# Transposing the rounded hidden codes of the feed-forward block by DMA instead of TensorE, for all but the last token tile

A Trainium2 kernel in raw Bass, reviewed for correctness before it was run.

## The reference

~~~python
import numpy as np
import jax
import jax.numpy as jnp
def _softmax(x, axis=-1):
    return jax.nn.softmax(x, axis=axis)
def _gelu(x):
    return jax.nn.gelu(x, approximate=True)
def _silu(x):
    return jax.nn.silu(x)
def _sigmoid(x):
    return jax.nn.sigmoid(x)
def _layernorm(x, axis=-1, eps=1e-05):
    m = jnp.mean(x, axis=axis, keepdims=True)
    v = jnp.var(x, axis=axis, keepdims=True)
    return (x - m) / jnp.sqrt(v + eps)
def _scatter_add(tgt, idx, src, axis=0):
    return tgt.at[idx].add(src)
def _segment_sum(src, seg, n):
    return jax.ops.segment_sum(src, seg, n)
kernel_name = 'mk_xattn_ffn_d1_seqx_r8_2c07eb'
def setup_inputs(seed: int=0):
    np.random.seed(seed)
    _w = jnp.asarray
    def _rec_inputs():
        import jax
        import jax.numpy as jnp
        _rk = jax.random.key(seed)
        x = 7.22e-05 + 1 * jax.random.normal(jax.random.fold_in(_rk, 1), (16, 56, 256), jnp.float32)
        _lenS = 56 - jax.random.randint(jax.random.fold_in(_rk, 7), (16,), 0, max(1, 56 // 4) + 1, jnp.int32)
        _lenS2 = 1500 - jax.random.randint(jax.random.fold_in(_rk, 8), (16,), 0, max(1, 1500 // 4) + 1, jnp.int32)
        _ctx_512P = jax.random.normal(jax.random.fold_in(_rk, 11), (16, 16, 64), jnp.float32)
        _ctx_512c = jax.random.dirichlet(jax.random.fold_in(_rk, 511), 0.3 * jnp.ones((16,), jnp.float32), (16, 1500))
        _ctx_512t = jnp.einsum('bsk,bkd->bsd', _ctx_512c, _ctx_512P)
        _ctx_512t = _ctx_512t * jax.lax.rsqrt(jnp.mean(jnp.square(_ctx_512t)) + 1e-12) * 0.953939
        ctx_512 = -0.000514642 + 1.00011 * (_ctx_512t + 0.3 * jax.random.normal(jax.random.fold_in(_rk, 611), (16, 1500, 64), jnp.float32))
        return (x, ctx_512)
    x, ctx_512 = _rec_inputs()
    def _L0_xattn_setup():
        import jax, jax.numpy as jnp
        import numpy as np
        B, S, H, NH, L = (2, 256, 256, 16, 64)
        HD = H // NH
        key = jax.random.key(seed)
        k1, k2, k3, k4, k5 = jax.random.split(key, 5)
        scale = 0.02
        return {'q': jax.random.normal(k1, (B, S, H), dtype=jnp.float32), 'latent_kv': jax.random.normal(k2, (B, S, L), dtype=jnp.float32), 'Wq': jax.random.normal(k3, (H, H), dtype=jnp.float32) * scale, 'Wkv_expand': jax.random.normal(k4, (2 * H, L), dtype=jnp.float32) * scale, 'Wout': jax.random.normal(k5, (H, H), dtype=jnp.float32) * scale}
    _L0_xattn_all = _L0_xattn_setup()
    _L0_xattn_in = {k: v for k, v in _L0_xattn_all.items() if k in ('Wq', 'Wkv_expand', 'Wout')}
    del _L0_xattn_all
    def _L0_ffn_setup():
        import jax, jax.numpy as jnp
        import numpy as np
        EPS = 1e-05
        def _quant_weight(w):
            scale = jnp.mean(jnp.abs(w)) + EPS
            wq = jnp.clip(jnp.round(w / scale), -1.0, 1.0)
            return (wq, scale)
        def _quant_act(x):
            s = jnp.max(jnp.abs(x), axis=-1, keepdims=True) / 127.0 + EPS
            xq = jnp.clip(jnp.round(x / s), -128.0, 127.0)
            return (xq, s)
        def _qlinear(x, w):
            wq, ws = _quant_weight(w)
            xq, xs = _quant_act(x)
            y = jnp.einsum('bsi,oi->bso', xq, wq)
            return y * xs * ws
        key = jax.random.key(seed)
        k1, k2, k3, k4 = jax.random.split(key, 4)
        H, I = (256, 1024)
        x = jax.random.normal(k1, (4, 512, H), dtype=jnp.float32)
        w_gate = jax.random.normal(k2, (I, H), dtype=jnp.float32) * (1.0 / np.sqrt(H))
        w_up = jax.random.normal(k3, (I, H), dtype=jnp.float32) * (1.0 / np.sqrt(H))
        w_down = jax.random.normal(k4, (H, I), dtype=jnp.float32) * (1.0 / np.sqrt(I))
        return {'x': x, 'w_gate': w_gate, 'w_up': w_up, 'w_down': w_down}
    _L0_ffn_all = _L0_ffn_setup()
    _L0_ffn_in = {k: v for k, v in _L0_ffn_all.items() if k in ('w_gate', 'w_up', 'w_down')}
    del _L0_ffn_all
    return {'x': x, 'ctx_512': ctx_512, 'L0_xattn_Wq': _L0_xattn_in['Wq'], 'L0_xattn_Wkv_expand': _L0_xattn_in['Wkv_expand'], 'L0_xattn_Wout': _L0_xattn_in['Wout'], 'L0_ffn_w_gate': _L0_ffn_in['w_gate'], 'L0_ffn_w_up': _L0_ffn_in['w_up'], 'L0_ffn_w_down': _L0_ffn_in['w_down']}
def reference(x, ctx_512, L0_xattn_Wq, L0_xattn_Wkv_expand, L0_xattn_Wout, L0_ffn_w_gate, L0_ffn_w_up, L0_ffn_w_down):
    import jax
    import jax.numpy as jnp
    def _L0_xattn_ref(q, latent_kv, Wq, Wkv_expand, Wout):
        import jax, jax.numpy as jnp
        import numpy as np
        B, S, H, NH, L = (2, 256, 256, 16, 64)
        HD = H // NH
        b, sq, _ = q.shape
        sk = latent_kv.shape[1]
        qp = q @ Wq.T
        kv = latent_kv @ Wkv_expand.T
        k, v = jnp.split(kv, 2, axis=-1)
        qh = qp.reshape(b, sq, NH, HD).transpose(0, 2, 1, 3)
        kh = k.reshape(b, sk, NH, HD).transpose(0, 2, 1, 3)
        vh = v.reshape(b, sk, NH, HD).transpose(0, 2, 1, 3)
        inv_sqrt_d = 1.0 / jnp.sqrt(jnp.float32(HD))
        scores = jnp.einsum('bhqd,bhkd->bhqk', qh, kh) * inv_sqrt_d
        causal = jnp.tril(jnp.ones((sq, sk), dtype=bool))
        scores = jnp.where(causal, scores, jnp.finfo(scores.dtype).min)
        attn = jax.nn.softmax(scores, axis=-1)
        out = jnp.einsum('bhqk,bhkd->bhqd', attn, vh)
        out = out.transpose(0, 2, 1, 3).reshape(b, sq, H)
        return out @ Wout.T
    def _L0_ffn_ref(x, w_gate, w_up, w_down):
        import jax, jax.numpy as jnp
        import numpy as np
        EPS = 1e-05
        def _quant_weight(w):
            scale = jnp.mean(jnp.abs(w)) + EPS
            wq = jnp.clip(jnp.round(w / scale), -1.0, 1.0)
            return (wq, scale)
        def _quant_act(x):
            s = jnp.max(jnp.abs(x), axis=-1, keepdims=True) / 127.0 + EPS
            xq = jnp.clip(jnp.round(x / s), -128.0, 127.0)
            return (xq, s)
        def _qlinear(x, w):
            wq, ws = _quant_weight(w)
            xq, xs = _quant_act(x)
            y = jnp.einsum('bsi,oi->bso', xq, wq)
            return y * xs * ws
        gate = jax.nn.silu(_qlinear(x, w_gate))
        up = _qlinear(x, w_up)
        return _qlinear(gate * up, w_down)
    x = x + _L0_xattn_ref(_layernorm(x, axis=-1), ctx_512, L0_xattn_Wq, L0_xattn_Wkv_expand, L0_xattn_Wout)
    x = x + _L0_ffn_ref(_layernorm(x, axis=-1), L0_ffn_w_gate, L0_ffn_w_up, L0_ffn_w_down)
    return x
_drawn_inputs = setup_inputs
def setup_inputs(seed=0):
    import zlib
    import numpy as np
    out = dict(_drawn_inputs(seed))
    spreads = {}
    factors = {'L0_xattn_Wq': 62.609}
    for name, (base, spread) in spreads.items():
        noise = np.random.default_rng([zlib.crc32(name.encode()), seed]).standard_normal(out[name].shape)
        drawn = base * np.exp(spread * noise) if base else spread * noise
        out[name] = jnp.asarray(drawn.astype(out[name].dtype))
    for name, factor in factors.items():
        out[name] = (out[name] * factor).astype(out[name].dtype)
    return out
~~~

## The kernel before

This version passed the check below.

Parts that the change does not touch are left out, as marked.

~~~python
from contextlib import ExitStack
from concourse import mybir
F32, BF16, F16 = mybir.dt.float32, mybir.dt.bfloat16, mybir.dt.float16
ALU = mybir.AluOpType
ACT = mybir.ActivationFunctionType
AX_X = mybir.AxisListType.X
P = 128
EPS = 1e-5
NEG = -3.0e38
MAGIC = 1.5 * 2.0 ** 23
CODED = MAGIC + 0x4600
NT_SLOT0 = 8
GU0 = NT_SLOT0
HT0 = GU0 + 2
DN0 = HT0 + 1
OP_SLOTS = [3, 4, 5, 6, 7, 9, 10]
AMAX_SLOTS = [4, 5, 6, 7, 8, 10, 11]
XQ_SLOTS = [6, 6, 8, 10, 11, 12, 13]
LN1_SLOTS = {-1: [1, 2, 3, 4, 5], 0: [], 1: [6], 2: [], 3: []}
ABS_SLOTS = {(0, 'scalar'): [0], (1, 'scalar'): [1], (3, 'scalar'): [2]}
MEAN_SLOTS = [1, 4, 4]
ROUND_SLOTS = [1, 2, 4, 4, 4, 6]
SIGN_SLOTS = [3, 4, 5, 5, 5, 7]
WARM_PRODUCTS = 6
WARM_MORE = {}
X_PARTS = [(0, 1), (1, 3), (3, 7)]
SYNC_LOADS = ['x0', 'ctx0', 'ctx1', 'hold0', 'x1', 'x2', 'hold1', 'f0', 'wo0', 'f1', 'f2']
ACT_LOADS = ['wkv0', 'ctx2', 'ctx3', 'wq0', 'tables']
K_FIRST, K_REST, K_ALL = (0, 1), (1, 4), (0, 4)
MISC_JOBS = {-1: [('wkvT', 0), ('ctxT', 0), ('wqT', 0), ('k', 0, (0, 1), (0, 1)), ('ctxT', 1), ('xT', 0), ('wkvT', 1), ('q', 0, 1),
# ... lines 31 to 37 left out
VECTOR_READS = [('k', 0, (0, 1), (0, 1)), ('v', 2), ('k', 0, (1, 4), (0,)), ('xT', 4), ('xT', 2), ('woT', 0), ('xT', 0)]
SUM_TILES = [5, 6]
AT_BEHIND = [3, 5, 8]
SUB_BEHIND = {0: 1, 1: 3, 2: 13, 3: 3}
WIDE = [('k', 0, K_FIRST, (0, 1)), ('k', 0, K_REST, (0,)), ('k', 0, K_REST, (1,))]
KEY_GROUPS = [[], [(0, 2), (2, 4)]]
WIDENINGS = {0: [], 1: [(1, 0, 1)], 2: [(1, 1, 0), (1, 1, 1)], 3: [(1, 0, 0)], 4: [], 5: []}
ROUNDER = [('gpsimd', 'gpsimd'), ('gpsimd', 'gpsimd'), ('gpsimd', 'gpsimd'), ('gpsimd', 'gpsimd'), ('gpsimd', 'gpsimd'),
 ('vector', 'gpsimd'), ('vector', 'vector')]
FINISHER = ['gpsimd', 'gpsimd', 'gpsimd', 'gpsimd', 'vector', 'gpsimd', 'vector']
def xattn_ffn(nc, x, ctx_512, wq, wkv, wout, w_gate, w_up, w_down, out):
    B, S, C = x.shape
    L = ctx_512.shape[2]
    I = w_gate.shape[0]
    HD = 16
    R = 3
    NB = 4
    NH = C // HD
    T = B * S
    NT = T // P
    HALVES = C // P
    NP = B // 2
    PJ = NP // 2
    Q = 64
    RH = 2
    NG4 = 4
    HV = HD + 1
    CT = RH * S
    KT = PJ * 2 * S
    VB = 4
    NC8 = I // P
    GC = 512
    NG = I // GC
    HC = GC // P
    WN = I * C
    WF = WN // P
    PIECE = 1024
    NPIECE = WF // PIECE
    SCALE = float(HD) ** -0.5
    assert T % P == 0 and S <= Q and HALVES == 2 and NG == 2 and KT <= 512 and NT == 7 and L == Q and NP == GU0
    SLOTS = DN0 + NT
    OP_AT = {s: t for t, s in enumerate(OP_SLOTS)}
    AMAX_AT = {s: t for t, s in enumerate(AMAX_SLOTS)}
    for slots in (OP_SLOTS, AMAX_SLOTS, MEAN_SLOTS, ROUND_SLOTS, SIGN_SLOTS):
        assert slots == sorted(slots)
    assert len(OP_AT) == len(AMAX_AT) == NT
    DV = 1
    assert [t for s in sorted(LN1_SLOTS) for t in LN1_SLOTS[s]] == list(range(DV, NT)) and max(LN1_SLOTS) <= OP_SLOTS[0]
    K_JOBS = [job for s in sorted(MISC_JOBS) for job in MISC_JOBS[s] if job[0] == "k"]
    Q_JOBS = [job for s in sorted(MISC_JOBS) for job in MISC_JOBS[s] if job[0] == "q"]
    misc = {s: list(MISC_JOBS.get(s, [])) for s in range(-1, SLOTS)}
    for w in range(3):
        misc[MEAN_SLOTS[w]] += [("mean", w)]
    for t in range(NT):
        misc[XQ_SLOTS[t]] += [("xqT", t)]
    def ht_halves(t):
        return [("ht", t, 0), ("ht", t, 1)] if t == NT - 1 else [("ht", t, None)]
    misc_no = {job: n for n, job in enumerate(misc[-1])}
    for s in range(SLOTS):
        at_jobs = [("aT", s - 2)] if 0 <= s - 2 < NP - 1 else []
        tr_jobs = [("tr", s - 1, 0), ("tr", s - 1, 1)] if 0 <= s - 1 < NP else []
        op_jobs = [("op", OP_AT[s])] if s in OP_AT else []
        pv_jobs = [("pv", s - 1)] if 0 <= s - 1 < NP else []
        ht_jobs = ht_halves(s - HT0) if 0 <= s - HT0 < NT else []
        dn_jobs = [("dn", s - DN0)] if 0 <= s - DN0 < NT else []
        at_last = [("aT", NP - 1)] if s == NP else []
        first_jobs = tr_jobs + at_jobs if s in AT_BEHIND else at_jobs + tr_jobs
        last_jobs = dn_jobs + ht_jobs if s == HT0 + NT - 1 else ht_jobs + dn_jobs
        for job in first_jobs + misc[s] + op_jobs + pv_jobs + at_last + last_jobs:
            misc_no[job] = len(misc_no)
    def reader(job):
        return "vector" if job in VECTOR_READS else "scalar"
    with ExitStack() as ctx:
        def sb(name, shape, dt=F32):
            return ctx.enter_context(nc.sbuf_tensor(name, shape, dt))
        def sem(name):
            return ctx.enter_context(nc.semaphore(name))
# ... lines 115 to 136 left out
        ident = sb("ident", [P, P])
        ident_h = sb("ident_h", [P, P], F16)
        sel = sb("sel", [P, Q], BF16)
        causal = sb("causal", [P, S], BF16)
# ... lines 141 to 154 left out
        amax = sb("amax", [P, 2, NT])
        s_tok = sb("s_tok", [P, 2, NT])
        r_tok = sb("r_tok", [P, 2, NT])
        s_out = sb("s_out", [P, 3, NT])
        asum = sb("asum", [P, 3])
        w_scale = sb("w_scale", [P, 3])
        w_inv = sb("w_inv", [P, 3])
        tern = sb("tern", [P, 3, WF], BF16)
        warm = tern[:, 0, 0:512]
        wT = sb("wT", [P, 2, NC8, HALVES, P], BF16)
        wdT = sb("wdT", [P, HALVES, NC8, P], BF16)
        h_sb = sb("h_sb", [P, 3, I])
        hT = sb("hT", [P, 2, NC8, P], BF16)
        o_sb = k_wide[:, 0, :, :, :].rearrange("p f h k -> p (f h k)").rearrange("p (t c) -> p t c", t=NT)
        g_sb = wf_sb[:, 0, :].rearrange("p (n i) -> p n i", n=2)
        h_int = wf_sb[:, 1, :].rearrange("p (n c i) -> p n c i", n=2, c=NG)
        SC = ctx.enter_context(nc.psum_tensor("sc", [P, 4, 512], F32))
        MI = [ctx.enter_context(nc.psum_tensor(f"bank{i}", [P, 512], F32)) for i in range(NB)]
        x_in = [sem(f"x_in{i}") for i in range(len(X_PARTS))]
        ctx_in = sem("ctx_in")
        wkv_in, wq_in, wo_in = sem("wkv_in"), sem("wq_in"), sem("wo_in")
        wf_in = [sem(f"wf_in{i}") for i in range(3)]
        wt_in = [sem(f"wt_in{i}") for i in range(3)]
        out_done = sem("out_done")
        const_ready = sem("const_ready")
# ... lines 180 to 186 left out
        veps_first, rstd_first, xn_first = sem("veps_first"), sem("rstd_first"), sem("xn_first")
        kw_ready = [[sem(f"kw_ready{c}{g}") for g in range(len(KEY_GROUPS[c]))] for c in range(2)]
        misc_written = sem("misc_written")
        misc_read = [sem(f"misc_read{i}") for i in range(NB)]
        scores_written, sub_ready = sem("scores_written"), sem("sub_ready")
        rden_ready = sem("rden_ready")
        veps_ready, negm_ready, rstd_ready = sem("veps_ready"), sem("negm_ready"), sem("rstd_ready")
        y_ready = sem("y_ready")
        yint_ready = sem("yint_ready")
        asum_ready = [sem(f"asum_ready{w}") for w in range(3)]
        w_inv_ready = sem("w_inv_ready")
        w_int_ready, tern_ready = sem("w_int_ready"), sem("tern_ready")
        gu_written, silu_ready, h_ready = sem("gu_written"), sem("silu_ready"), sem("h_ready")
        gu_scale_ready = sem("gu_scale_ready")
        table_in_ready = sem("table_in_ready")
        warm_ready = sem("warm_ready")
        o_ready = sem("o_ready")
        r_ready = sem("r_ready")
        hint_ready = {(e, c): sem(f"hint_{e}{c}") for e in ("gpsimd", "vector", "scalar") for c in range(NG)}
        def rounded(t, c):
            e = ROUNDER[t][c]
            return hint_ready[e, c], sum(ROUNDER[i][c] == e for i in range(t + 1))
        def wait_read(eng, *jobs):
            for bank in range(NB):
                counts = [misc_no[j] // NB + 1 for j in jobs if misc_no[j] % NB == bank]
                if counts:
                    eng.wait_ge(misc_read[bank], max(counts))
        def misc_read_at(job):
            return misc_read[misc_no[job] % NB], misc_no[job] // NB + 1
        def finished(t):
            if FINISHER[t] == "vector":
                return misc_read_at(("dn", t))
            return o_ready, FINISHER[:t + 1].count("gpsimd")
        CONSTS = ["ident", "minus_half", "head_mask", "sel", "causal", "ident_h"]
        def const(eng, name):
            eng.wait_ge(const_ready, CONSTS.index(name) + 1)
        def x_part(t):
            return next(i for i, (a, b) in enumerate(X_PARTS) if a <= t < b)
        def widen(eng, ops, c, hf, g):
            j0, j1 = KEY_GROUPS[c][g]
            cols = slice(2 * S * j0, 2 * S * j1)
            n = 2 * S * (j1 - j0)
            const(eng, "head_mask")
            wait_read(eng, *[job for job in K_JOBS if job[1] == c and job[2][0] <= j0 < job[2][1] and hf in job[3]])
            ops.tensor_tensor(k_wide[:, c, hf, :, cols], kT[:, c, hf, None, cols].to_broadcast([P, RH, n]),
                              head_mask[:, 0:RH, None].to_broadcast([P, RH, n]),
                              ALU.mult).then_inc(kw_ready[c][g], 1)
        x_v = x.rearrange("b s c -> (b s) c").rearrange("(t p) c -> p t c", p=P)
        out_v = out.rearrange("b s c -> (b s) c").rearrange("(t p) c -> p t c", p=P)
        def round_h(eng, ops, engine, t, c):
            if ROUNDER[t][c] != engine:
                return
            eng.wait_ge(r_ready, t + 1)
            if t >= 2:
                eng.wait_ge(misc_written, misc_no[("ht", t - 2, None)] + 1)
            ops.tensor_scalar(h_int[:, t % 2, c, :], h_sb[:, t % 3, GC * c:GC * c + GC], r_tok[:, 1, t:t + 1], CODED,
                              ALU.mult, ALU.add).then_inc(hint_ready[engine, c], 1)
        block = ctx.enter_context(nc.Block())
        def load(eng, name):
            kind, i = (name[:-1], int(name[-1])) if name[-1].isdigit() else (name, 0)
            if kind == "hold":
                eng.wait_ge((wkv_in, x_in[1])[i], 16)
                return
            if kind == "x":
                a, b = X_PARTS[i]
                eng.dma_start(x_sb[:, a:b, :], x_v[:, a:b, :]).then_inc(x_in[i], 16)
            elif kind == "ctx":
                eng.dma_start(ctx_sb[S // 2 * i:S // 2 * i + S // 2, :, :],
                              ctx_512[i::4, 0:S, :].rearrange("b (k e) l -> k b (e l)", e=2)).then_inc(ctx_in, 16)
            elif kind == "wkv":
                eng.dma_start(wkv_sb[:, :, :], wkv.rearrange("(p o) c -> p o c", o=4)).then_inc(wkv_in, 16)
            elif kind == "wq":
                eng.dma_start(wq_sb[:, :, :], wq.rearrange("(o p) c -> p o c", p=P)).then_inc(wq_in, 16)
            elif kind == "wo":
                eng.dma_start(wo_sb[:, :, :], wout.rearrange("(o p) c -> p o c", p=P)).then_inc(wo_in, 16)
            else:
                w = (w_gate, w_up, w_down)[i]
                eng.dma_start(wf_sb[:, i, :].rearrange("p (a c) -> p a c", c=w.shape[1]),
                              w.rearrange("(a p) c -> p a c", p=P)).then_inc(wf_in[i], 16)
        def read_misc(eng, copy, job):
            n = misc_no[job]
            kind, i = job[0], job[1]
            bank = MI[n % NB]
            eng.wait_ge(misc_written, n + 1)
            if kind == "wkvT":
                last = copy(wkvT[:, C * i:C * i + C], bank[:, 0:C])
            elif kind == "ctxT":
                last = copy(ctxT[:, KT // 2 * i:KT // 2 * i + KT // 2].rearrange("l (k e) -> l e k", e=2),
# ... lines 275 to 295 left out
            elif kind in ("wqT", "woT"):
                last = copy((wqT if kind == "wqT" else woT)[:, :, :],
                            bank[:, :].rearrange("p (i o) -> p i o", i=HALVES))
            elif kind == "xT":
                last = copy(xnT[:, :, P * i:P * i + P], bank[:, 0:C].rearrange("p (i o) -> p i o", i=HALVES))
            elif kind == "q":
                p0, p1 = job[1:]
                last = copy(qT[:, :, 2 * p0:2 * p1, 0:S],
                            bank[:, 0:HALVES * 2 * S * (p1 - p0)].rearrange("p (i b q) -> p i b q", i=HALVES, q=S), scale=SCALE)
            elif kind == "v":
                eng.wait_ge(pads_ready, 1)
                for par in range(2):
                    last = copy(v_wide[:, VB * i:VB * i + VB, :, HV * par:HV * par + HD],
                                bank[:, :].rearrange("p (b h d) -> p b h d", b=VB, d=HD),
                                scale=parity_mask[:, par:par + 1])
            elif kind == "mean":
                last = copy(w_scale[:, i:i + 1], bank[:, 0:1], bias=EPS)
            elif kind == "tr":
                if i >= 2:
                    eng.wait_ge(misc_written, misc_no[("pv", i - 2)] + 1)
                n0 = 4 * 2 * S * job[2]
                last = nc.scalar.activation(pT[:, i % 2, n0:n0 + 4 * 2 * S].rearrange("p (m b q) -> p m b q", m=4, b=2),
                                            bank[:, :].rearrange("p (m b q) -> p m b q", m=4, b=2)[:, :, :, 0:S], ACT.Exp)
            elif kind == "aT":
                last = copy(attnT[:, :, 2 * S * i:2 * S * i + 2 * S].rearrange("p i (b q) -> p i b q", b=2),
                            bank[:, 0:C].rearrange("p (i b q) -> p i b q", i=HALVES, b=2)[:, :, :, 0:S])
            elif kind == "xqT":
                codes = bank[:, :].bitcast(F16)[:, 0:C].rearrange("p (i o) -> p i o", i=HALVES)
                last = copy(xqT[:, i, :, :], codes, scale=256.0, bias=-1536.0)
            elif kind == "ht":
                if i >= 2:
                    eng.wait_ge(misc_written, misc_no[("dn", i - 2)] + 1)
                c0, c1 = (0, NC8) if job[2] is None else (HC * job[2], HC * job[2] + HC)
                codes = bank[:, :].bitcast(F16)[:, 0:P * (c1 - c0)]
                last = copy(hT[:, i % 2, c0:c1, :], codes.rearrange("p (c q) -> p c q", q=P), scale=256.0, bias=-1536.0)
            last.then_inc(misc_read[n % NB], 1)
        @block.sync
        def _(sp):
            for name in SYNC_LOADS:
                load(sp, name)
            for w in range(3):
                dst = wT[:, w, :, :, :].rearrange("p a k o -> p (a k) o") if w < 2 else \
                    wdT[:, :, :, :].rearrange("p k c o -> p (k c) o")
                sp.wait_ge(tern_ready, NPIECE * (w + 1))
                sp.dma_start_transpose(dst, tern[:, w, :]).then_inc(wt_in[w], 16)
            for t in range(NT):
                sp.wait_ge(*finished(t))
                sp.dma_start(out_v[:, t, :], o_sb[:, t, :]).then_inc(out_done, 16)
            sp.wait_ge(out_done, 16 * NT)
        @block.gpsimd
        def _(pool):
            def done(ins):
                ins.then_inc(const_ready, 1)
            def diagonal(ap, base, cols):
                return nc.gpsimd.affine_select(out=ap, in_=ap, compare_op=ALU.not_equal, fill=1.0, base=base,
                                               pattern=[[-1, cols]], channel_multiplier=1)
            own = sem("pool_chain")
            n = [0]
            def link(ins):
                n[0] += 1
                ins.then_inc(own, 1)
# ... lines 357 to 391 left out
            def first_layer_norm(s):
                for t in LN1_SLOTS.get(s, []):
                    moments_to_factors(t)
                    power(t)
                    if t >= 4:
                        pool.wait_ge(misc_written, misc_no[("xT", t - 4)] + 1)
                    normalise(t, t, xn_sb[:, t % 4, :], xn_ready)
            for t in range(DV):
# ... lines 400 to 437 left out
            def round_tokens(s):
                if s in AMAX_AT:
                    t = AMAX_AT[s]
                    pool.wait_ge(y_ready, t + 1)
                    if t >= 2:
                        pool.wait_ge(misc_written, misc_no[("xqT", t - 2)] + 1)
                    nc.gpsimd.tensor_scalar(y_int[:, t % 2, :], y_sb[:, t % 2, :], r_tok[:, 0, t:t + 1], CODED,
                                            ALU.mult, ALU.add).then_inc(yint_ready, 1)
# ... lines 446 to 457 left out
            def add_residual(s):
                t = s - DN0
                if 0 <= t < NT and FINISHER[t] != "vector":
                    wait_read(pool, ("dn", t))
                    nc.gpsimd.tensor_tensor(o_sb[:, t, :], o_sb[:, t, :], x_sb[:, t, :],
                                            ALU.add).then_inc(o_ready, 1)
# ... lines 464 to 486 left out
        def _(act):
            def load_tables(function):
                nc.scalar.activation(table_out[:, :], table_in[:, :], function)
            for name in ACT_LOADS:
                if name == "tables":
                    act.wait_ge(table_in_ready, 1)
                    load_tables(ACT.Exp)
                else:
                    load(act, name)
            def copy(dst, src, scale=1.0, bias=0.0):
                return nc.scalar.activation(dst, src, ACT.Copy, scale=scale, bias=bias)
            for job in misc[-1]:
# ... lines 499 to 514 left out
            def sum_magnitudes(s):
                for w in ABS_SLOTS.get((s, "scalar"), []):
                    act.wait_ge(wf_in[w], 16)
                    nc.scalar.activation(tern[:, w, :], wf_sb[:, w, :], ACT.Abs,
                                         accum_out=asum[:, w:w + 1]).then_inc(asum_ready[w], 1)
            def ternary_signs(s):
                for i in range(3 * NPIECE):
                    if s == SIGN_SLOTS[i]:
                        act.wait_ge(w_int_ready, i + 1)
                        w, c = divmod(i, NPIECE)
                        cols = slice(PIECE * c, PIECE * c + PIECE)
                        nc.scalar.activation(tern[:, w, cols], wf_sb[:, w, cols], ACT.Sign,
                                             bias=minus_magic[:, :]).then_inc(tern_ready, 1)
            def read_sum(s):
                if s in OP_AT and OP_AT[s] in SUM_TILES:
                    t = OP_AT[s]
                    n = misc_no[("op", t)]
                    act.wait_ge(stats_ready, NT + t + 1)
                    copy(x_sb[:, t, :], MI[n % NB][:, 0:C]).then_inc(misc_read[n % NB], 1)
            def silu_gate(s, c):
                t = s - GU0
                if 0 <= t < NT:
                    act.wait_ge(gu_scale_ready, t + 1)
                    j = 4 * t + 2 * c
                    act.wait_ge(gu_written, j + 1)
                    if t >= 2:
                        act.wait_ge(h_ready, NG * (t - 2) + c + 1)
                    nc.scalar.activation(g_sb[:, t % 2, GC * c:GC * c + GC], SC[:, j % 4, :], ACT.Silu,
                                         scale=s_out[:, 0, t:t + 1]).then_inc(silu_ready, 1)
            def round_gated(s, c):
                t = s - GU0
                if 0 <= t < NT and ROUNDER[t][c] == "scalar":
                    act.wait_ge(r_ready, t + 1)
                    if t >= 2:
                        act.wait_ge(misc_written, misc_no[("ht", t - 2, None)] + 1)
                    copy(h_int[:, t % 2, c, :], h_sb[:, t % 3, GC * c:GC * c + GC], scale=r_tok[:, 1, t:t + 1],
                         bias=CODED).then_inc(hint_ready["scalar", c], 1)
            def read_gated(s):
                if 0 <= s - HT0 < NT:
                    read_misc(act, copy, ht_halves(s - HT0)[0])
            def scale_down_product(s):
                t = s - DN0
                if 0 <= t < NT and FINISHER[t] != "vector":
                    n = misc_no[("dn", t)]
                    act.wait_ge(misc_written, n + 1)
                    act.wait_ge(dn_scale_ready, t + 1)
                    nc.scalar.activation(o_sb[:, t, :], MI[n % NB][:, 0:C], ACT.Copy,
                                         scale=s_out[:, 2, t:t + 1]).then_inc(misc_read[n % NB], 1)
            for s in range(NT_SLOT0):
                if s not in AT_BEHIND:
                    read_attention(s - 2)
                exponentials(s)
                if s in AT_BEHIND:
                    read_attention(s - 2)
                read_misc_banks(s, 0, None)
                read_sum(s)
                ternary_signs(s)
                sum_magnitudes(s)
            for s in range(NT_SLOT0, SLOTS):
                if s == NT_SLOT0 and s not in AT_BEHIND:
                    read_attention(s - 2)
                exponentials(s)
                if s == NT_SLOT0 and s in AT_BEHIND:
                    read_attention(s - 2)
                read_misc_banks(s, 0, None)
                silu_gate(s, 0)
                if s == NT_SLOT0:
                    read_attention(s - 1)
                silu_gate(s, 1)
                read_sum(s)
                read_gated(s)
                scale_down_product(s)
                round_gated(s - 1, 0)
                round_gated(s - 1, 1)
        @block.vector
        def _(dve):
            def copy(dst, src, scale=None, bias=None):
                if bias is not None:
                    return nc.vector.tensor_scalar(dst, src, 1.0 if scale is None else scale, bias, ALU.mult, ALU.add)
                if scale is not None:
                    return nc.vector.tensor_scalar(dst, src, scale, 1.0, ALU.mult, ALU.mult)
                return nc.vector.tensor_copy(dst, src)
            nc.vector.memset(table_in[:, :], 0.0).then_inc(table_in_ready, 1)
            nc.vector.memset(warm[:, :], 0.0).then_inc(warm_ready, 1)
# ... lines 599 to 647 left out
            def subtract_maxima(s):
                u = s
                if u < NP:
                    dve.wait_ge(max_ready, u + 1)
                    if u >= R:
                        dve.wait_ge(misc_written, misc_no[("tr", u - R, 1)] + 1)
                    nc.vector.tensor_tensor(shifted[:, u % R, :, 0:S].rearrange("p (g h) k -> p g h k", g=NG4),
                                            scores_of(),
# ... lines 656 to 658 left out
            def divide_by_sums(u):
                if 0 <= u < NP:
                    n = misc_no[("pv", u)]
                    sums = MI[n % NB][:, 0:NH * HV].rearrange("p (h d) -> p h d", h=NH)
                    dve.wait_ge(misc_written, n + 1)
                    nc.vector.reciprocal(rden[:, u % 2, :, None], sums[:, :, HD:HV]).then_inc(rden_ready, 1)
                    dve.wait_ge(rden_ready, u + 1)
                    if u >= 2:
                        dve.wait_ge(misc_written, misc_no[("aT", u - 2)] + 1)
                    nc.vector.tensor_tensor(attn[:, u % 2, :].rearrange("p (h d) -> p h d", h=NH), sums[:, :, 0:HD],
                                            rden[:, u % 2, :, None].to_broadcast([P, NH, HD]),
# ... lines 670 to 673 left out
            def add_attention(s):
                if s in OP_AT and OP_AT[s] not in SUM_TILES:
                    t = OP_AT[s]
                    n = misc_no[("op", t)]
                    dve.wait_ge(misc_written, n + 1)
                    nc.vector.tensor_tensor(x_sb[:, t, :], MI[n % NB][:, 0:C], x_sb[:, t, :],
                                            ALU.add).then_inc(misc_read[n % NB], 1)
            def second_stats(s):
                if s in OP_AT:
                    t = OP_AT[s]
                    if t in SUM_TILES:
                        n = misc_no[("op", t)]
                        dve.wait_ge(misc_written, n + 1)
                        nc.vector.bn_stats(stats[:, NT + t, :], MI[n % NB][:, 0:C]).then_inc(stats_ready, 1)
                    else:
# ... lines 689 to 717 left out
            def gate_times_up(s, c):
                t = s - GU0
                if 0 <= t < NT:
                    j = 4 * t + 2 * c + 1
                    cols = slice(GC * c, GC * c + GC)
                    dve.wait_ge(gu_written, j + 1)
                    dve.wait_ge(silu_ready, NG * t + c + 1)
                    if t >= 3:
                        dve.wait_ge(*rounded(t - 3, c))
                    nc.vector.scalar_tensor_tensor(h_sb[:, t % 3, cols], SC[:, j % 4, :], s_out[:, 1, t:t + 1],
                                                   g_sb[:, t % 2, cols], ALU.mult, ALU.mult).then_inc(h_ready, 1)
            def gated_maxima(s):
                t = s - GU0
                if 0 <= t < NT:
                    dve.wait_ge(h_ready, NG * (t + 1))
                    nc.vector.tensor_reduce(amax[:, 1, t:t + 1], h_sb[:, t % 3, :], axis=AX_X, op=ALU.max,
                                            apply_absolute_value=True).then_inc(h_amax_ready, 1)
# ... lines 735 to 752 left out
            def add_down_product(s):
                t = s - DN0
                if 0 <= t < NT:
                    if FINISHER[t] != "vector":
                        return
                    n = misc_no[("dn", t)]
                    dve.wait_ge(misc_written, n + 1)
                    dve.wait_ge(dn_scale_ready, t + 1)
                    nc.vector.scalar_tensor_tensor(o_sb[:, t, :], MI[n % NB][:, 0:C], s_out[:, 2, t:t + 1],
# ... lines 762 to 799 left out
        def _(pe):
            def mm(*a, **k):
                return nc.tensor.matmul(*a, **k)
            def take_bank(job):
                n = misc_no[job]
                if n >= NB:
                    pe.wait_ge(misc_read[n % NB], n // NB)
                return MI[n % NB]
            def write_values(i):
# ... lines 809 to 814 left out
                for b in range(VB):
                    c0 = S * (VB * i + b)
                    for half in range(2):
                        rows = slice(Q * half, Q * half + Q)
                        for par in range(2):
                            last = mm(both[half][Q * par:Q * par + Q, P * b:P * b + P], ctxT[rows, c0:c0 + Q],
                                      wv[rows, par, :, :], start=True, stop=True)
                            if b == VB - 1 and par == 1:
                                last.then_inc(misc_written, 1)
            def write_misc(job):
                kind, i = job[0], job[1]
# ... lines 826 to 851 left out
                elif kind in ("wqT", "woT"):
                    pe.wait_ge(wq_in if kind == "wqT" else wo_in, 16)
                    w = wq_sb if kind == "wqT" else wo_sb
                    for a in range(HALVES):
# ... lines 856 to 879 left out
                elif kind == "xqT":
# ... lines 881 to 883 left out
                    for a in range(HALVES):
                        last = nc.tensor.transpose(bank[:, :].bitcast(F16)[:, P * a:P * a + P],
                                                   codes[:, 2 * P * a:2 * P * a + 2 * P:2], ident_h[:, :])
                last.then_inc(misc_written, 1)
            def scores(s):
                u = s
# ... lines 890 to 897 left out
                wait_read(pe, *[job for job in Q_JOBS if job[1] == u])
                wait_read(pe, *[job for job in WIDE if job[1] == c and job[2][0] <= j < job[2][1]])
                for g, (j0, _) in enumerate(KEY_GROUPS[c]):
                    if j0 == j:
# ... lines 902 to 916 left out
            def transpose_scores(s):
                u = s - 1
                if 0 <= u < NP:
                    pe.wait_ge(sub_ready, u + 1)
                    for r in range(2):
                        bank = take_bank(("tr", u, r))
                        for m in range(4):
                            h0 = NH // 2 * r + 2 * m
                            last = nc.tensor.transpose(bank[:, P * m:P * m + P],
                                                       shifted[:, u % R, h0:h0 + 2, :].rearrange("p h k -> p (h k)"),
                                                       ident[:, :])
                        last.then_inc(misc_written, 1)
            def products_with_v(s):
                u = s - 1
                if 0 <= u < NP:
                    bank = take_bank(("pv", u))
                    wait_read(pe, ("tr", u, 0), ("tr", u, 1), ("v", u // 2))
                    for m in range(NH // 2):
                        g, hf = divmod(m, 2)
                        jp = NG4 * hf + g
                        for par in range(2):
                            c0 = 2 * S * m + S * par
                            last = mm(bank[Q * par:Q * par + Q, 2 * HV * jp:2 * HV * jp + 2 * HV], pT[:, u % 2, c0:c0 + Q],
                                      v_wide[:, 2 * u + par, jp, :], start=True, stop=True)
                    last.then_inc(misc_written, 1)
            def transpose_attention(u):
                if 0 <= u < NP:
                    bank = take_bank(("aT", u))
                    wait_read(pe, ("pv", u))
                    for a in range(HALVES):
                        last = nc.tensor.transpose(bank[:, P * a:P * a + P], attn[:, u % 2, P * a:P * a + P], ident[:, :])
                    last.then_inc(misc_written, 1)
            def gate_up(s, c):
                t = s - GU0
                if 0 <= t < NT:
                    for w in range(2):
# ... lines 953 to 961 left out
                        for a in range(HALVES):
                            last = mm(SC[:, j % 4, :], xqT[:, t, a, :], wT[:, w, HC * c:HC * c + HC, a, :],
                                      start=(a == 0), stop=(a == HALVES - 1))
                        last.then_inc(gu_written, 1)
# ... lines 966 to 976 left out
            def output_projection(s):
                if s in OP_AT:
                    t = OP_AT[s]
                    need = (P * (t + 1) - 1) // (2 * S)
                    pe.wait_ge(x_in[x_part(t)], 16)
                    bank = take_bank(("op", t))
                    wait_read(pe, ("woT", 0), *[("aT", u) for u in range(need + 1)])
                    whole = t in SUM_TILES
                    if whole:
                        mm(bank[:, 0:C], ident[:, :], x_sb[:, t, :], start=True, stop=False)
                    for a in range(HALVES):
                        last = mm(bank[:, 0:C], attnT[:, a, P * t:P * t + P], woT[:, a, :],
                                  start=(a == 0 and not whole), stop=(a == HALVES - 1))
                    last.then_inc(misc_written, 1)
            def transpose_gated(s):
                t = s - HT0
                if 0 <= t < NT:
                    jobs = ht_halves(t)
                    for h in range(NG):
                        if h < len(jobs):
                            codes_out = take_bank(jobs[h])[:, :].bitcast(F16)
                        pe.wait_ge(*rounded(t, h))
                        codes = h_int[:, t % 2, h, :].bitcast(F16)
                        for c in range(HC):
                            c0 = P * c + (GC * h if len(jobs) == 1 else 0)
                            last = nc.tensor.transpose(codes_out[:, c0:c0 + P], codes[:, 2 * P * c:2 * P * c + 2 * P:2],
                                                       ident_h[:, :])
                        if h >= NG - len(jobs):
                            last.then_inc(misc_written, 1)
            def down_projection(s):
                t = s - DN0
                if 0 <= t < NT:
                    bank = take_bank(("dn", t))
                    if t == 0:
                        pe.wait_ge(wt_in[2], 16)
                    for c in range(NC8):
                        if c % HC == 0 and c // HC < len(ht_halves(t)):
                            wait_read(pe, ht_halves(t)[c // HC])
                        last = mm(bank[:, 0:C], hT[:, t % 2, c, :], wdT[:, :, c, :],
                                  start=(c == 0), stop=(c == NC8 - 1))
                    last.then_inc(misc_written, 1)
            for s in range(NT_SLOT0):
                scores(s)
                if s not in AT_BEHIND:
                    transpose_attention(s - 2)
                transpose_scores(s)
                if s in AT_BEHIND:
                    transpose_attention(s - 2)
                misc_products(s)
                output_projection(s)
                products_with_v(s)
            for s in range(NT_SLOT0, SLOTS):
                if s == NT_SLOT0 and s not in AT_BEHIND:
                    transpose_attention(s - 2)
                transpose_scores(s)
                if s == NT_SLOT0 and s in AT_BEHIND:
                    transpose_attention(s - 2)
                misc_products(s)
# ... lines 1035 to 1039 left out
                gate_up(s, 1)
                if s == HT0 + NT - 1:
                    down_projection(s)
                    transpose_gated(s)
# ... lines 1044 to 1046 left out
_INS = ["x", "ctx_512", "L0_xattn_Wq", "L0_xattn_Wkv_expand", "L0_xattn_Wout",
        "L0_ffn_w_gate", "L0_ffn_w_up", "L0_ffn_w_down"]
_OUTS = [((16, 56, 256), "float32")]
def kernel(**inputs):
# ... lines 1051 to 1056 left out
    for name in _INS:
        a = _np.ascontiguousarray(inputs[name])
        arrays[f"in_{name}_dram"] = a
        args.append(nc.dram_tensor(f"in_{name}_dram", a.shape, _mybir.dt.from_np(a.dtype), kind="ExternalInput").ap())
    for i, (shape, dtype) in enumerate(_OUTS):
        dt = _mybir.dt.from_np(_np.dtype(dtype))
        args.append(nc.dram_tensor(f"out_{i}_dram", shape, dt, kind="ExternalOutput").ap())
# ... lines 1064 to 1067 left out
~~~

## The change

Take the transposes of the rounded gated activations off TensorE and the PSUM bank rotation for token tiles 0 to 5. ScalarE subtracts the coding constant, writes the integer codes as bf16 into a double-buffered `h_codes`, and the sync engine transposes them from SBUF to SBUF into `hT`. The last tile keeps the TensorE path, because nothing would hide the DMA latency there. Output stores are interleaved with the transposes on the sync queue.

~~~diff
--- before.py
+++ after.py
@@ -12,8 +12,9 @@
 NT_SLOT0 = 8
 GU0 = NT_SLOT0
 HT0 = GU0 + 2
 DN0 = HT0 + 1
+NARROW0 = HT0 - 1
 OP_SLOTS = [3, 4, 5, 6, 7, 9, 10]
 AMAX_SLOTS = [4, 5, 6, 7, 8, 10, 11]
 XQ_SLOTS = [6, 6, 8, 10, 11, 12, 13]
 LN1_SLOTS = {-1: [1, 2, 3, 4, 5], 0: [], 1: [6], 2: [], 3: []}
@@ -90,9 +91,9 @@
         misc[MEAN_SLOTS[w]] += [("mean", w)]
     for t in range(NT):
         misc[XQ_SLOTS[t]] += [("xqT", t)]
     def ht_halves(t):
-        return [("ht", t, 0), ("ht", t, 1)] if t == NT - 1 else [("ht", t, None)]
+        return [("ht", t, 0), ("ht", t, 1)] if t == NT - 1 else []
     misc_no = {job: n for n, job in enumerate(misc[-1])}
     for s in range(SLOTS):
         at_jobs = [("aT", s - 2)] if 0 <= s - 2 < NP - 1 else []
         tr_jobs = [("tr", s - 1, 0), ("tr", s - 1, 1)] if 0 <= s - 1 < NP else []
@@ -163,8 +164,9 @@
         warm = tern[:, 0, 0:512]
         wT = sb("wT", [P, 2, NC8, HALVES, P], BF16)
         wdT = sb("wdT", [P, HALVES, NC8, P], BF16)
         h_sb = sb("h_sb", [P, 3, I])
+        h_codes = sb("h_codes", [P, 2, I], BF16)
         hT = sb("hT", [P, 2, NC8, P], BF16)
         o_sb = k_wide[:, 0, :, :, :].rearrange("p f h k -> p (f h k)").rearrange("p (t c) -> p t c", t=NT)
         g_sb = wf_sb[:, 0, :].rearrange("p (n i) -> p n i", n=2)
         h_int = wf_sb[:, 1, :].rearrange("p (n c i) -> p n c i", n=2, c=NG)
@@ -197,8 +199,9 @@
         w_inv_ready = sem("w_inv_ready")
         w_int_ready, tern_ready = sem("w_int_ready"), sem("tern_ready")
         gu_written, silu_ready, h_ready = sem("gu_written"), sem("silu_ready"), sem("h_ready")
         gu_scale_ready = sem("gu_scale_ready")
+        codes_ready, ht_in = sem("codes_ready"), [sem(f"ht_in{i}") for i in range(2)]
         table_in_ready = sem("table_in_ready")
         warm_ready = sem("warm_ready")
         o_ready = sem("o_ready")
         r_ready = sem("r_ready")
@@ -237,9 +240,9 @@
             if ROUNDER[t][c] != engine:
                 return
             eng.wait_ge(r_ready, t + 1)
             if t >= 2:
-                eng.wait_ge(misc_written, misc_no[("ht", t - 2, None)] + 1)
+                eng.wait_ge(codes_ready, t - 1)
             ops.tensor_scalar(h_int[:, t % 2, c, :], h_sb[:, t % 3, GC * c:GC * c + GC], r_tok[:, 1, t:t + 1], CODED,
                               ALU.mult, ALU.add).then_inc(hint_ready[engine, c], 1)
         block = ctx.enter_context(nc.Block())
         def load(eng, name):
@@ -324,9 +327,9 @@
                 last = copy(xqT[:, i, :, :], codes, scale=256.0, bias=-1536.0)
             elif kind == "ht":
                 if i >= 2:
                     eng.wait_ge(misc_written, misc_no[("dn", i - 2)] + 1)
-                c0, c1 = (0, NC8) if job[2] is None else (HC * job[2], HC * job[2] + HC)
+                c0, c1 = HC * job[2], HC * job[2] + HC
                 codes = bank[:, :].bitcast(F16)[:, 0:P * (c1 - c0)]
                 last = copy(hT[:, i % 2, c0:c1, :], codes.rearrange("p (c q) -> p c q", q=P), scale=256.0, bias=-1536.0)
             last.then_inc(misc_read[n % NB], 1)
         @block.sync
@@ -337,11 +340,20 @@
                 dst = wT[:, w, :, :, :].rearrange("p a k o -> p (a k) o") if w < 2 else \
                     wdT[:, :, :, :].rearrange("p k c o -> p (k c) o")
                 sp.wait_ge(tern_ready, NPIECE * (w + 1))
                 sp.dma_start_transpose(dst, tern[:, w, :]).then_inc(wt_in[w], 16)
-            for t in range(NT):
+            def store(t):
                 sp.wait_ge(*finished(t))
                 sp.dma_start(out_v[:, t, :], o_sb[:, t, :]).then_inc(out_done, 16)
+            for t in range(NT - 1):
+                sp.wait_ge(codes_ready, t + 1)
+                if t >= 2:
+                    sp.wait_ge(misc_written, misc_no[("dn", t - 2)] + 1)
+                sp.dma_start_transpose(hT[:, t % 2, :, :], h_codes[:, t % 2, :]).then_inc(ht_in[t % 2], 16)
+                if t >= 2:
+                    store(t - 2)
+            for t in range(NT - 3, NT):
+                store(t)
             sp.wait_ge(out_done, 16 * NT)
         @block.gpsimd
         def _(pool):
             def done(ins):
@@ -545,14 +557,23 @@
                 t = s - GU0
                 if 0 <= t < NT and ROUNDER[t][c] == "scalar":
                     act.wait_ge(r_ready, t + 1)
                     if t >= 2:
-                        act.wait_ge(misc_written, misc_no[("ht", t - 2, None)] + 1)
+                        act.wait_ge(codes_ready, t - 1)
                     copy(h_int[:, t % 2, c, :], h_sb[:, t % 3, GC * c:GC * c + GC], scale=r_tok[:, 1, t:t + 1],
                          bias=CODED).then_inc(hint_ready["scalar", c], 1)
             def read_gated(s):
-                if 0 <= s - HT0 < NT:
-                    read_misc(act, copy, ht_halves(s - HT0)[0])
+                if s - HT0 == NT - 1:
+                    read_misc(act, copy, ht_halves(NT - 1)[0])
+            def narrow_codes(s):
+                t = s - NARROW0
+                if 0 <= t < NT - 1:
+                    for c in range(NG):
+                        act.wait_ge(*rounded(t, c))
+                    if t >= 2:
+                        act.wait_ge(ht_in[t % 2], 16 * (t // 2))
+                    copy(h_codes[:, t % 2, :].rearrange("p (c i) -> p c i", c=NG), h_int[:, t % 2, :, :],
+                         bias=-CODED).then_inc(codes_ready, 1)
             def scale_down_product(s):
                 t = s - DN0
                 if 0 <= t < NT and FINISHER[t] != "vector":
                     n = misc_no[("dn", t)]
@@ -582,8 +603,9 @@
                     read_attention(s - 1)
                 silu_gate(s, 1)
                 read_sum(s)
                 read_gated(s)
+                narrow_codes(s)
                 scale_down_product(s)
                 round_gated(s - 1, 0)
                 round_gated(s - 1, 1)
         @block.vector
@@ -989,29 +1011,28 @@
                                   start=(a == 0 and not whole), stop=(a == HALVES - 1))
                     last.then_inc(misc_written, 1)
             def transpose_gated(s):
                 t = s - HT0
-                if 0 <= t < NT:
+                if t == NT - 1:
                     jobs = ht_halves(t)
                     for h in range(NG):
-                        if h < len(jobs):
-                            codes_out = take_bank(jobs[h])[:, :].bitcast(F16)
+                        codes_out = take_bank(jobs[h])[:, :].bitcast(F16)
                         pe.wait_ge(*rounded(t, h))
                         codes = h_int[:, t % 2, h, :].bitcast(F16)
                         for c in range(HC):
-                            c0 = P * c + (GC * h if len(jobs) == 1 else 0)
-                            last = nc.tensor.transpose(codes_out[:, c0:c0 + P], codes[:, 2 * P * c:2 * P * c + 2 * P:2],
+                            last = nc.tensor.transpose(codes_out[:, P * c:P * c + P], codes[:, 2 * P * c:2 * P * c + 2 * P:2],
                                                        ident_h[:, :])
-                        if h >= NG - len(jobs):
-                            last.then_inc(misc_written, 1)
+                        last.then_inc(misc_written, 1)
             def down_projection(s):
                 t = s - DN0
                 if 0 <= t < NT:
                     bank = take_bank(("dn", t))
                     if t == 0:
                         pe.wait_ge(wt_in[2], 16)
+                    if t < NT - 1:
+                        pe.wait_ge(ht_in[t % 2], 16 * (t // 2 + 1))
                     for c in range(NC8):
-                        if c % HC == 0 and c // HC < len(ht_halves(t)):
+                        if c % HC == 0 and t == NT - 1:
                             wait_read(pe, ht_halves(t)[c // HC])
                         last = mm(bank[:, 0:C], hT[:, t % 2, c, :], wdT[:, :, c, :],
                                   start=(c == 0), stop=(c == NC8 - 1))
                     last.then_inc(misc_written, 1)
~~~

## The check

The check is the build for the chip, then a run in the instruction-level simulator with its race detector on. The run must end, and the outputs must be finite and agree with the reference within bounds. The ways it can end:

A. it passes
B. a data race: two accesses to the same memory (SBUF, PSUM or DRAM) that nothing orders, a PSUM bank conflict among them
C. a semaphore race: a wait that different increments can meet, or an increment or clear that is not ordered with a wait and can change what the wait sees
D. deadlock or hang: instructions wait on each other for ever, whether the build finds the cycle, the simulator stops, or the run times out
E. NaN or inf turns up in an output or on the way
F. wrong values: finite, but they differ from the reference by more than the check allows
G. a read of memory that was never written or still holds another tile's data, or an access out of bounds
H. the build refuses the kernel: no space, an operand or instruction that the hardware rules do not allow, or a check of the builder such as low-precision accumulation
I. the chip stops the program with an error

## The review, before the run

Constants: NT=7, GU0=8, NARROW0=9, HT0=10, DN0=11, SLOTS=18. Tn below is the DMA transpose of tile n.

**h_int (two slots).** The rounders write it. `narrow_codes` reads it for tiles 0–5, and TensorE reads it for tile 6.
- Reuse waits on `codes_ready, t - 1`. Narrowing t-2 is increment number t-1, so the count is exact; tile 6 waits for 5, which is tile 4.
- `narrow_codes` waits on `rounded(t, c)` for both halves. Tile 5 needs vector count 1 for half 0 and gpsimd count 6 for half 1.

**h_codes (two slots).** ScalarE writes after `ht_in[t % 2] >= 16 * (t // 2)`. Tiles 2 and 3 need 16, tiles 4 and 5 need 32, so T(t-2) has finished reading. SP reads after `codes_ready >= t + 1`.

**ht_in.** T(t) is issued only after narrowing t, which itself waited for T(t-2). Each semaphore therefore has one DMA in flight, and no partial counts can mix. TensorE waits for `16 * (t // 2 + 1)`: 16, 16, 32, 32, 48, 48.

**hT.** T(t) waits for the `misc_written` count of `("dn", t - 2)`, the last reader of that slot. For tile 6 the `ht` copies into slot 0 still wait for `("dn", 4)`. That is behind T4, because dn4 waited on `ht_in[0] >= 48`.

**Bank rotation.** Job numbers come from the same lists that order TensorE. From slot 8 the visible jobs are tr70, tr71, aT6, xqT2, pv7, aT7, op5, xqT3, op6, xqT4, dn0, xqT5, dn1, xqT6, dn2, dn3, dn4, dn5, ht60, ht61, dn6.
- The job four earlier is always read in an earlier slot where the numbering changed: dn2 needs dn0 (slot 11), dn4 needs dn1 (slot 12), dn5 needs xqT6 (slot 13), ht60 needs dn2 (slot 13), ht61 needs dn3 (slot 14), dn6 needs dn4 (VectorE, slot 15).
- Slot 16 keeps dn5 before ht6 in both the list and the TensorE code.

**Cycles.** SP runs T0, T1, T2, store 0, T3, store 1, T4, store 2, T5, store 3, then stores 4 to 6.
- T3 needs store 0, so ScalarE slot 11 and the gpsimd addition. It is first needed by narrowing 5 and dn3, both in slot 14.
- T4 needs dn2 and store 1, and is needed in slot 15. T5 needs dn3 and store 2, and is needed in slot 16.
- In each ScalarE slot `silu_gate` precedes `narrow_codes`, so VectorE's wait on `silu_ready` for the next tile does not hang on the narrowing. No tile has ScalarE as rounder, so the late `round_gated(s - 1, ...)` cannot block ScalarE on itself.

**Least trusted place.** ScalarE slot s now waits for the rounding of tile s-9 before `scale_down_product(s)`, and gpsimd's `add_residual(s)` waits for that product. If gpsimd rounded tile s-9 after `add_residual(s)` within slot s, slot 11 would close a cycle. The gpsimd loop is not shown. Rounding first, or rounding one slot earlier, is safe, and it is the natural order since the addition can only run late in a slot.

**Layout.** `h_codes` column 512c+i equals block 4c+i//128, so `hT[p, k, q] = h_codes[q, 128k+p]`, the same result as the TensorE path. The operands have the form already used for `tern` into `wdT`: 2-byte dtype, 128 partitions, [P, k, 128] destination in SBUF. The Trainium skill's DMA page serialises transposes only across streams and says ordinary DMAs beside one need nothing; every transpose here is on SP.

**Numerics.** CODED = 12600832 is below 2^24, so adding `-CODED` in fp32 gives the integer exactly. Magnitudes up to 127 are exact in bf16.

**Space and names.** `h_codes` adds 4 KiB per partition. A rough tally with the hidden tensors guessed gives about 190 KiB, against about 208 KiB usable by the skill's SBUF page. No visible lookup of `("ht", t, None)` survives, and `[0]` and `[c // HC]` are applied only to tile 6. Hidden VectorE code reading the second half should still see two jobs for tile 6.

**Uninitialised reads.** `hT` and `h_codes` slots are fully written before each read.

Chances: A 79%, B 3%, C 1%, D 8%, E 1%, F 2%, G 1%, H 4%, I 1%.

Forecast: A

## The result

The version passed the check.

## An earlier try

An earlier version of this change failed with a semaphore race:

~~~text
SemaphoreRace: SP (I-72) increments semaphore 155:ht_in from 16 to 32 and is not ordered after PE (I-1790)'s wait for it >= 16, which can be met by SP (I-70) (incremented it to 16) and also by this update: on hardware the wait may pass after either.
~~~

From that version to this one:

~~~diff
--- before.py
+++ after.py
@@ -194,19 +194,19 @@
         rden_ready = sem("rden_ready")
         veps_ready, negm_ready, rstd_ready = sem("veps_ready"), sem("negm_ready"), sem("rstd_ready")
         y_ready = sem("y_ready")
         yint_ready = sem("yint_ready")
         asum_ready = [sem(f"asum_ready{w}") for w in range(3)]
         w_inv_ready = sem("w_inv_ready")
         w_int_ready, tern_ready = sem("w_int_ready"), sem("tern_ready")
         gu_written, silu_ready, h_ready = sem("gu_written"), sem("silu_ready"), sem("h_ready")
         gu_scale_ready = sem("gu_scale_ready")
-        codes_ready, ht_in = sem("codes_ready"), sem("ht_in")
+        codes_ready, ht_in = sem("codes_ready"), [sem(f"ht_in{i}") for i in range(2)]
         table_in_ready = sem("table_in_ready")
         warm_ready = sem("warm_ready")
         o_ready = sem("o_ready")
         r_ready = sem("r_ready")
         hint_ready = {(e, c): sem(f"hint_{e}{c}") for e in ("gpsimd", "vector", "scalar") for c in range(NG)}
         def rounded(t, c):
             e = ROUNDER[t][c]
             return hint_ready[e, c], sum(ROUNDER[i][c] == e for i in range(t + 1))
         def wait_read(eng, *jobs):
@@ -342,19 +342,19 @@
                 sp.wait_ge(tern_ready, NPIECE * (w + 1))
                 sp.dma_start_transpose(dst, tern[:, w, :]).then_inc(wt_in[w], 16)
             def store(t):
                 sp.wait_ge(*finished(t))
                 sp.dma_start(out_v[:, t, :], o_sb[:, t, :]).then_inc(out_done, 16)
             for t in range(NT - 1):
                 sp.wait_ge(codes_ready, t + 1)
                 if t >= 2:
                     sp.wait_ge(misc_written, misc_no[("dn", t - 2)] + 1)
-                sp.dma_start_transpose(hT[:, t % 2, :, :], h_codes[:, t % 2, :]).then_inc(ht_in, 16)
+                sp.dma_start_transpose(hT[:, t % 2, :, :], h_codes[:, t % 2, :]).then_inc(ht_in[t % 2], 16)
                 if t >= 2:
                     store(t - 2)
             for t in range(NT - 3, NT):
                 store(t)
             sp.wait_ge(out_done, 16 * NT)
         @block.gpsimd
         def _(pool):
             def done(ins):
                 ins.then_inc(const_ready, 1)
@@ -564,19 +564,19 @@
             def read_gated(s):
                 if s - HT0 == NT - 1:
                     read_misc(act, copy, ht_halves(NT - 1)[0])
             def narrow_codes(s):
                 t = s - NARROW0
                 if 0 <= t < NT - 1:
                     for c in range(NG):
                         act.wait_ge(*rounded(t, c))
                     if t >= 2:
-                        act.wait_ge(ht_in, 16 * (t - 1))
+                        act.wait_ge(ht_in[t % 2], 16 * (t // 2))
                     copy(h_codes[:, t % 2, :].rearrange("p (c i) -> p c i", c=NG), h_int[:, t % 2, :, :],
                          bias=-CODED).then_inc(codes_ready, 1)
             def scale_down_product(s):
                 t = s - DN0
                 if 0 <= t < NT and FINISHER[t] != "vector":
                     n = misc_no[("dn", t)]
                     act.wait_ge(misc_written, n + 1)
                     act.wait_ge(dn_scale_ready, t + 1)
                     nc.scalar.activation(o_sb[:, t, :], MI[n % NB][:, 0:C], ACT.Copy,
@@ -1023,19 +1023,19 @@
                                                        ident_h[:, :])
                         last.then_inc(misc_written, 1)
             def down_projection(s):
                 t = s - DN0
                 if 0 <= t < NT:
                     bank = take_bank(("dn", t))
                     if t == 0:
                         pe.wait_ge(wt_in[2], 16)
                     if t < NT - 1:
-                        pe.wait_ge(ht_in, 16 * (t + 1))
+                        pe.wait_ge(ht_in[t % 2], 16 * (t // 2 + 1))
                     for c in range(NC8):
                         if c % HC == 0 and t == NT - 1:
                             wait_read(pe, ht_halves(t)[c // HC])
                         last = mm(bank[:, 0:C], hT[:, t % 2, c, :], wdT[:, :, c, :],
                                   start=(c == 0), stop=(c == NC8 - 1))
                     last.then_inc(misc_written, 1)
             for s in range(NT_SLOT0):
                 scores(s)
                 if s not in AT_BEHIND:
~~~

## Which parts matter

Each of these was run through the same check:

- the change without its part at lines 341 to 549 (from `for t in range(NT):`) of the kernel before: deadlocked ("DeadlockException: Deadlock detected! / simulate(): machine quiescent with 23 timeline(s) still parked — deadlock: /   core 0 I-1774: parked on DeviceAcquire { device: Engine { engine: PE, component: WAIT_STAGE }, role: OTHER, parts: DeviceParts { mask: 65535, mode: 0 } }")
- the change without its part at lines 553 to 586 (from `if 0 <= s - HT0 < NT:`) of the kernel before: was refused by the build ("IndexError: list index out of range /   line 1075, in kernel: xattn_ffn(nc, *args) /   line 498, in xattn_ffn: @block.scalar")

## Why

**The completion semaphores, `ht_in`.** The earlier try settles this place. It had one `ht_in` for all six transposes and failed: "SP (I-72) increments semaphore 155:ht_in from 16 to 32 and is not ordered after PE (I-1790)'s wait for it >= 16".

From 16 to 32 is the second increment, so it belongs to tile 1's transpose. TensorE waited for 16 only in tile 0's `down_projection`. SP issued tile 1's transpose after `codes_ready, t + 1`, which comes from ScalarE and says nothing of that TensorE wait. Two transposes could also be in flight on one count.

With `ht_in[t % 2]`, a semaphore next rises at tile t+2, and both of its waiters come before that.
- TensorE waits in `down_projection(t)`, then writes ("dn", t). SP issues transpose t+2 only after `sp.wait_ge(misc_written, misc_no[("dn", t - 2)] + 1)`.
- ScalarE waits in `narrow_codes` for tile t+2, then raises `codes_ready` to t+3. SP waits for that count before transpose t+2.

The other difference shown is the target arithmetic that follows from the split: `16 * (t // 2 + 1)` on TensorE gives 16, 16, 32, 32, 48, 48, and `16 * (t // 2)` on ScalarE gives 16, 16, 32, 32 for tiles 2 to 5.

A slip to `16 * (t // 2 + 1)` on ScalarE would make narrowing 2 wait for transpose 2. That transpose comes after narrowing 2 through `codes_ready`, so neither could run. Not run.

**The SP loop.** The first part left out holds this loop and the new wait in `round_gated`, which no tile reaches because `ROUNDER` names no "scalar". Without them the run deadlocked, with a PE wait stage among the parked timelines. In code order, TensorE reaches `pe.wait_ge(ht_in[t % 2], ...)` in tile 0's down projection, before it writes ("dn", 0). SP, still with the old store loop, first waits for `finished(0)`, which needs that product. Nothing raises `ht_in`. The message names no semaphore, so this placement comes from the code.

**`hT`.** The same `misc_written` wait keeps transpose t from overwriting a slot that down projection t-2 still reads. Tile 6 comes through the "ht" branch of `read_misc`, which keeps its wait on ("dn", 4); the call for its second half is not shown.

**`h_int` and `h_codes`.** The rounders wait on `codes_ready, t - 1`, the count that narrowing t-2 raises. ScalarE rewrites an `h_codes` slot only after transpose t-2 has completed. In `round_h`, the old `misc_no[("ht", t - 2, None)]` would look up a job that no longer exists (not run); the same line in `round_gated` stayed in the first run above, where no tile reaches it.

**Job lists.** `ht_halves` is now empty for tiles 0 to 5, so the users that need an entry had to change; the loop that numbers the jobs takes the empty list as it stands. Without the new `read_gated` and `narrow_codes`, the build ended in "IndexError: list index out of range" in the scalar block: the old `read_gated` takes `ht_halves(s - HT0)[0]` at the first hidden tile. That refusal comes before simulation and shows nothing about the ordering of `narrow_codes`.

**Numbers.** CODED is 12600832. Between 2^23 and 2^24 the fp32 step is 1, so adding `-CODED` returns the integer code, and codes up to 127 are exact in bf16. The old path decoded the same integer from the fp16 low half with scale 256 and bias -1536.

**Not settled.** No run removes the `misc_written` wait alone or the ScalarE wait on `ht_in` alone. No run keeps the deadlocking variant's other waits while changing only the order of stores and transposes on SP. The gpsimd loop is left out above; the pass shows only that its actual order does not deadlock here.

## On a chip

The pass does not show how the SBUF-to-SBUF crossbar transposes behave in flight on silicon, where two can be outstanding at once. The Trainium skill's page "DMA: Bandwidth & Descriptors" reports silent corruption for transposes on different streams, and the code shown issues all of its DMA transposes from SP, so the measured case does not arise there; no chip run is shown.

## The review in hindsight

The forecast was right. The step that decided it was the `ht_in` paragraph together with the `hT` paragraph: exact counts per parity, and transpose t held behind ("dn", t-2).

The review closed the semaphore with "Each semaphore therefore has one DMA in flight, and no partial counts can mix." That argument runs through `narrow_codes`, so it places ScalarE's wait, and with it the completion of T(t-2), before the next increment. The earlier try failed on TensorE's wait. SP's wait on `misc_no[("dn", t - 2)] + 1`, which the review gave as protection for the buffer `hT` and counted under Cycles, also places that one before the next increment. The line was there to be read as doing both jobs.

The semaphore race was given 1%, yet it was the fault an earlier version of this change had met. The place named as least trusted, the order of rounding and `add_residual` on gpsimd, is closed by the pass. The arithmetic on `CODED` and the removal of `("ht", t, None)` agree with the passing run, and the IndexError of the second part left out shows why `read_gated` had to change.

## What to carry to other kernels

When DMA completions signal through a shared semaphore whose waits are all `wait_ge`, show that the issuer of the next DMA is behind a wait for the earlier one's full count, as here through `narrow_codes` and `codes_ready`; where it is not, list every engine that waits on it and show for each one what places its wait before the next increment. One semaphore per buffer slot helps where the slot's reuse wait already sits behind the reader's wait, as it does here with `misc_written`. When work moves from one engine's job list to a DMA, check both that something still raises every new semaphore and that every user of the shortened list copes with an empty entry.
